# Delivery of the first routing-root sets to the expert units: source of the loads, and the semaphores and counts that go with it

A Trainium2 kernel in raw Bass, reviewed for correctness before it was run.

## The reference

~~~python
import numpy as np
import jax
import jax.numpy as jnp
def _softmax(x, axis=-1):
    return jax.nn.softmax(x, axis=axis)
def _gelu(x):
    return jax.nn.gelu(x, approximate=True)
def _silu(x):
    return jax.nn.silu(x)
def _sigmoid(x):
    return jax.nn.sigmoid(x)
def _layernorm(x, axis=-1, eps=1e-05):
    m = jnp.mean(x, axis=axis, keepdims=True)
    v = jnp.var(x, axis=axis, keepdims=True)
    return (x - m) / jnp.sqrt(v + eps)
def _scatter_add(tgt, idx, src, axis=0):
    return tgt.at[idx].add(src)
def _segment_sum(src, seg, n):
    return jax.ops.segment_sum(src, seg, n)
kernel_name = 'mk_decoder_postln_d1_seqx_r8_e9cbe8'
def setup_inputs(seed: int=0):
    np.random.seed(seed)
    _w = jnp.asarray
    def _rec_inputs():
        import jax
        import jax.numpy as jnp
        _rk = jax.random.key(seed)
        x = -0.0002928 + 1 * jax.random.normal(jax.random.fold_in(_rk, 1), (8, 128, 128), jnp.float32)
        _lenS = 128 - jax.random.randint(jax.random.fold_in(_rk, 7), (8,), 0, max(1, 128 // 4) + 1, jnp.int32)
        _lenS2 = 128 - jax.random.randint(jax.random.fold_in(_rk, 8), (8,), 0, max(1, 128 // 4) + 1, jnp.int32)
        _ctx_1024P = jax.random.normal(jax.random.fold_in(_rk, 11), (8, 16, 128), jnp.float32)
        _ctx_1024c = jax.random.dirichlet(jax.random.fold_in(_rk, 511), 0.3 * jnp.ones((16,), jnp.float32), (8, 128))
        _ctx_1024t = jnp.einsum('bsk,bkd->bsd', _ctx_1024c, _ctx_1024P)
        _ctx_1024t = _ctx_1024t * jax.lax.rsqrt(jnp.mean(jnp.square(_ctx_1024t)) + 1e-12) * 0.953939
        ctx_1024 = -1.39393e-06 + 0.999914 * (_ctx_1024t + 0.3 * jax.random.normal(jax.random.fold_in(_rk, 611), (8, 128, 128), jnp.float32))
        return (x, ctx_1024)
    x, ctx_1024 = _rec_inputs()
    def _L0_attn_setup():
        import jax, jax.numpy as jnp
        import numpy as np
        B, N, D = (1, 256, 128)
        H = 16
        HD = D // H
        MAX_REL = 100
        NUM_EMB = 2 * MAX_REL - 1
        NEG = 100000000.0
        def _rel_pos_logits(q_pos, rel_emb):
            L = q_pos.shape[0]
            pad_len = max(L - MAX_REL, 0)
            start = max(MAX_REL - L, 0)
            padded = jnp.pad(rel_emb, ((0, 0), (pad_len, pad_len), (0, 0)))
            used = padded[:, start:start + 2 * L - 1, :]
            q4 = q_pos.reshape(L, -1, H, HD)
            logits = jnp.einsum('lbhd,hmd->lbhm', q4, used)
            logits = logits.reshape(L, -1, 2 * L - 1)
            if pad_len > 0:
                logits = logits.at[:, :, :pad_len].add(-NEG)
                logits = logits.at[:, :, -pad_len:].add(-NEG)
            bh = logits.shape[1]
            x = jnp.pad(logits, ((0, 0), (0, 0), (0, 1)))
            x = jnp.transpose(x, (1, 0, 2)).reshape(bh, L * 2 * L)
            x = jnp.pad(x, ((0, 0), (0, L - 1)))
            x = x.reshape(bh, L + 1, 2 * L - 1)
            return x[:, :L, L - 1:]
        key = jax.random.key(seed)
        ks = jax.random.split(key, 6)
        x = jax.random.normal(ks[0], (B, N, D), dtype=jnp.float32)
        qkv_w = jax.random.normal(ks[1], (3 * D, D), dtype=jnp.float32) * 0.02
        qkv_b = jnp.zeros((3 * D,), dtype=jnp.float32)
        proj_w = jax.random.normal(ks[2], (D, D), dtype=jnp.float32) * 0.02
        proj_b = jnp.zeros((D,), dtype=jnp.float32)
        rel_emb = jax.random.normal(ks[3], (H, NUM_EMB, HD), dtype=jnp.float32) * HD ** (-0.5)
        return {'x': x, 'qkv_w': qkv_w, 'qkv_b': qkv_b, 'proj_w': proj_w, 'proj_b': proj_b, 'rel_emb': rel_emb}
    _L0_attn_all = _L0_attn_setup()
    _L0_attn_in = {k: v for k, v in _L0_attn_all.items() if k in ('qkv_w', 'qkv_b', 'proj_w', 'proj_b', 'rel_emb')}
    del _L0_attn_all
    def _L0_xattn_setup():
        import jax, jax.numpy as jnp
        import numpy as np
        DIM = 128
        N_HEADS = 16
        HEAD_DIM = DIM // N_HEADS
        key = jax.random.key(seed)
        ks = jax.random.split(key, 7)
        B, S = (2, 256)
        scale = 0.02
        return {'q': jax.random.normal(ks[0], (B, S, DIM), dtype=jnp.float32), 'k': jax.random.normal(ks[1], (B, S, DIM), dtype=jnp.float32), 'v': jax.random.normal(ks[2], (B, S, DIM), dtype=jnp.float32), 'wq': jax.random.normal(ks[3], (DIM, DIM), dtype=jnp.float32) * scale, 'wk': jax.random.normal(ks[4], (DIM, DIM), dtype=jnp.float32) * scale, 'wv': jax.random.normal(ks[5], (DIM, DIM), dtype=jnp.float32) * scale, 'wo': jax.random.normal(ks[6], (DIM, DIM), dtype=jnp.float32) * scale}
    _L0_xattn_all = _L0_xattn_setup()
    _L0_xattn_in = {k: v for k, v in _L0_xattn_all.items() if k in ('wq', 'wk', 'wv', 'wo')}
    del _L0_xattn_all
    def _L0_ffn_setup():
        import jax, jax.numpy as jnp
        import numpy as np
        H = 128
        E = 64
        K = 8
        G = 8
        TOPK_GROUP = 4
        I_MOE = 64
        I_SHARED = 256
        SCALE = 2.5
        def relu2(x):
            return jnp.square(jax.nn.relu(x))
        def _route(xf, router_w, correction_bias):
            T = xf.shape[0]
            logits = xf @ router_w.T
            scores = jax.nn.sigmoid(logits)
            sfc = scores + correction_bias[None, :]
            grp = sfc.reshape(T, G, E // G)
            top2, _ = jax.lax.top_k(grp, 2)
            group_scores = top2.sum(-1)
            _, gidx = jax.lax.top_k(group_scores, TOPK_GROUP)
            gmask = jnp.zeros((T, G), sfc.dtype).at[jnp.arange(T)[:, None], gidx].set(1.0)
            emask = jnp.repeat(gmask, E // G, axis=1)
            masked = jnp.where(emask > 0, sfc, 0.0)
            _, tidx = jax.lax.top_k(masked, K)
            tw = jnp.take_along_axis(scores, tidx, axis=1)
            tw = tw / (tw.sum(-1, keepdims=True) + 1e-20)
            return (tidx, tw * SCALE)
        key = jax.random.key(seed)
        ks = jax.random.split(key, 7)
        x = jax.random.normal(ks[0], (2, 128, H), dtype=jnp.float32)
        router_w = jax.random.normal(ks[1], (E, H), dtype=jnp.float32) * 0.02
        correction_bias = jax.random.normal(ks[2], (E,), dtype=jnp.float32) * 0.01
        up_w = jax.random.normal(ks[3], (E, H, I_MOE), dtype=jnp.float32) * 0.02
        down_w = jax.random.normal(ks[4], (E, I_MOE, H), dtype=jnp.float32) * 0.02
        shared_up_w = jax.random.normal(ks[5], (H, I_SHARED), dtype=jnp.float32) * 0.02
        shared_down_w = jax.random.normal(ks[6], (I_SHARED, H), dtype=jnp.float32) * 0.02
        return {'x': x, 'router_w': router_w, 'correction_bias': correction_bias, 'up_w': up_w, 'down_w': down_w, 'shared_up_w': shared_up_w, 'shared_down_w': shared_down_w}
    _L0_ffn_all = _L0_ffn_setup()
    _L0_ffn_in = {k: v for k, v in _L0_ffn_all.items() if k in ('router_w', 'correction_bias', 'up_w', 'down_w', 'shared_up_w', 'shared_down_w')}
    del _L0_ffn_all
    return {'x': x, 'ctx_1024': ctx_1024, 'L0_attn_qkv_w': _L0_attn_in['qkv_w'], 'L0_attn_qkv_b': _L0_attn_in['qkv_b'], 'L0_attn_proj_w': _L0_attn_in['proj_w'], 'L0_attn_proj_b': _L0_attn_in['proj_b'], 'L0_attn_rel_emb': _L0_attn_in['rel_emb'], 'L0_xattn_wq': _L0_xattn_in['wq'], 'L0_xattn_wk': _L0_xattn_in['wk'], 'L0_xattn_wv': _L0_xattn_in['wv'], 'L0_xattn_wo': _L0_xattn_in['wo'], 'L0_ffn_router_w': _L0_ffn_in['router_w'], 'L0_ffn_correction_bias': _L0_ffn_in['correction_bias'], 'L0_ffn_up_w': _L0_ffn_in['up_w'], 'L0_ffn_down_w': _L0_ffn_in['down_w'], 'L0_ffn_shared_up_w': _L0_ffn_in['shared_up_w'], 'L0_ffn_shared_down_w': _L0_ffn_in['shared_down_w']}
def reference(x, ctx_1024, L0_attn_qkv_w, L0_attn_qkv_b, L0_attn_proj_w, L0_attn_proj_b, L0_attn_rel_emb, L0_xattn_wq, L0_xattn_wk, L0_xattn_wv, L0_xattn_wo, L0_ffn_router_w, L0_ffn_correction_bias, L0_ffn_up_w, L0_ffn_down_w, L0_ffn_shared_up_w, L0_ffn_shared_down_w):
    import jax
    import jax.numpy as jnp
    def _L0_attn_ref(x, qkv_w, qkv_b, proj_w, proj_b, rel_emb):
        import jax, jax.numpy as jnp
        import numpy as np
        B, N, D = (1, 256, 128)
        H = 16
        HD = D // H
        MAX_REL = 100
        NUM_EMB = 2 * MAX_REL - 1
        NEG = 100000000.0
        def _rel_pos_logits(q_pos, rel_emb):
            L = q_pos.shape[0]
            pad_len = max(L - MAX_REL, 0)
            start = max(MAX_REL - L, 0)
            padded = jnp.pad(rel_emb, ((0, 0), (pad_len, pad_len), (0, 0)))
            used = padded[:, start:start + 2 * L - 1, :]
            q4 = q_pos.reshape(L, -1, H, HD)
            logits = jnp.einsum('lbhd,hmd->lbhm', q4, used)
            logits = logits.reshape(L, -1, 2 * L - 1)
            if pad_len > 0:
                logits = logits.at[:, :, :pad_len].add(-NEG)
                logits = logits.at[:, :, -pad_len:].add(-NEG)
            bh = logits.shape[1]
            x = jnp.pad(logits, ((0, 0), (0, 0), (0, 1)))
            x = jnp.transpose(x, (1, 0, 2)).reshape(bh, L * 2 * L)
            x = jnp.pad(x, ((0, 0), (0, L - 1)))
            x = x.reshape(bh, L + 1, 2 * L - 1)
            return x[:, :L, L - 1:]
        b, n, d = x.shape
        qkv = x @ qkv_w.T + qkv_b
        qkv = qkv.reshape(b, n, 3, H, HD).transpose(2, 0, 3, 1, 4)
        q, k, v = (qkv[0], qkv[1], qkv[2])
        scale = 1.0 / np.sqrt(HD).astype(np.float32)
        logits = jnp.einsum('bhqd,bhkd->bhqk', q, k) * scale
        q_pos = jnp.transpose(q, (0, 2, 1, 3)).reshape(n, b * H, HD)
        pos = _rel_pos_logits(q_pos, rel_emb).reshape(b, H, n, n)
        probs = jax.nn.softmax(logits + pos, axis=-1)
        out = jnp.einsum('bhqk,bhkd->bhqd', probs, v)
        out = jnp.transpose(out, (0, 2, 1, 3)).reshape(b, n, d)
        return out @ proj_w.T + proj_b
    def _L0_xattn_ref(q, k, v, wq, wk, wv, wo):
        import jax, jax.numpy as jnp
        import numpy as np
        DIM = 128
        N_HEADS = 16
        HEAD_DIM = DIM // N_HEADS
        B, S, _ = q.shape
        H, D = (N_HEADS, HEAD_DIM)
        xq = (q @ wq.T).reshape(B, S, H, D).transpose(0, 2, 1, 3)
        xk = (k @ wk.T).reshape(B, S, H, D).transpose(0, 2, 1, 3)
        xv = (v @ wv.T).reshape(B, S, H, D).transpose(0, 2, 1, 3)
        scores = jnp.einsum('bhqd,bhkd->bhqk', xq, xk) / jnp.sqrt(jnp.float32(D))
        causal = jnp.tril(jnp.ones((S, S), dtype=bool))
        scores = jnp.where(causal, scores, -jnp.inf)
        attn = jax.nn.softmax(scores.astype(jnp.float32), axis=-1).astype(xq.dtype)
        out = jnp.einsum('bhqk,bhkd->bhqd', attn, xv)
        out = out.transpose(0, 2, 1, 3).reshape(B, S, H * D)
        return out @ wo.T
    def _L0_ffn_ref(x, router_w, correction_bias, up_w, down_w, shared_up_w, shared_down_w):
        import jax, jax.numpy as jnp
        import numpy as np
        H = 128
        E = 64
        K = 8
        G = 8
        TOPK_GROUP = 4
        I_MOE = 64
        I_SHARED = 256
        SCALE = 2.5
        def relu2(x):
            return jnp.square(jax.nn.relu(x))
        def _route(xf, router_w, correction_bias):
            T = xf.shape[0]
            logits = xf @ router_w.T
            scores = jax.nn.sigmoid(logits)
            sfc = scores + correction_bias[None, :]
            grp = sfc.reshape(T, G, E // G)
            top2, _ = jax.lax.top_k(grp, 2)
            group_scores = top2.sum(-1)
            _, gidx = jax.lax.top_k(group_scores, TOPK_GROUP)
            gmask = jnp.zeros((T, G), sfc.dtype).at[jnp.arange(T)[:, None], gidx].set(1.0)
            emask = jnp.repeat(gmask, E // G, axis=1)
            masked = jnp.where(emask > 0, sfc, 0.0)
            _, tidx = jax.lax.top_k(masked, K)
            tw = jnp.take_along_axis(scores, tidx, axis=1)
            tw = tw / (tw.sum(-1, keepdims=True) + 1e-20)
            return (tidx, tw * SCALE)
        B, S, Hd = x.shape
        xf = x.reshape(-1, Hd)
        T = xf.shape[0]
        tidx, tw = _route(xf.astype(jnp.float32), router_w, correction_bias)
        combine = jnp.zeros((T, E), xf.dtype).at[jnp.arange(T)[:, None], tidx].add(tw.astype(xf.dtype))
        def body(acc, ew):
            wu, wd, c = ew
            return (acc + c[:, None] * (relu2(xf @ wu) @ wd), None)
        routed, _ = jax.lax.scan(body, jnp.zeros_like(xf), (up_w, down_w, combine.T))
        shared = relu2(xf @ shared_up_w) @ shared_down_w
        return (routed + shared).reshape(B, S, Hd)
    x = _layernorm(x + _L0_attn_ref(x, L0_attn_qkv_w, L0_attn_qkv_b, L0_attn_proj_w, L0_attn_proj_b, L0_attn_rel_emb), axis=-1)
    x = _layernorm(x + _L0_xattn_ref(x, ctx_1024, ctx_1024, L0_xattn_wq, L0_xattn_wk, L0_xattn_wv, L0_xattn_wo), axis=-1)
    x = _layernorm(x + _L0_ffn_ref(x, L0_ffn_router_w, L0_ffn_correction_bias, L0_ffn_up_w, L0_ffn_down_w, L0_ffn_shared_up_w, L0_ffn_shared_down_w), axis=-1)
    return x
_drawn_inputs = setup_inputs
def setup_inputs(seed=0):
    import zlib
    import numpy as np
    out = dict(_drawn_inputs(seed))
    spreads = {'L0_attn_qkv_b': (0.0, 0.317), 'L0_attn_proj_b': (0.0, 0.1)}
    factors = {'L0_attn_qkv_w': 8.0,
     'L0_attn_rel_emb': 8.0,
     'L0_xattn_wq': 8.0,
     'L0_xattn_wk': 8.0,
     'L0_ffn_router_w': 6.981,
     'L0_ffn_correction_bias': 8.0,
     'L0_ffn_up_w': 7.047,
     'L0_ffn_down_w': 6.476,
     'L0_ffn_shared_up_w': 3.175,
     'L0_ffn_shared_down_w': 2.931}
    for name, (base, spread) in spreads.items():
        noise = np.random.default_rng([zlib.crc32(name.encode()), seed]).standard_normal(out[name].shape)
        drawn = base * np.exp(spread * noise) if base else spread * noise
        out[name] = jnp.asarray(drawn.astype(out[name].dtype))
    for name, factor in factors.items():
        out[name] = (out[name] * factor).astype(out[name].dtype)
    return out
~~~

## The kernel before

This version passed the check below.

Parts that the change does not touch are left out, as marked.

~~~python
from contextlib import ExitStack
import concourse.bass as bass
from concourse import mybir
F32 = mybir.dt.float32
BF16 = mybir.dt.bfloat16
F16 = mybir.dt.float16
F32R = mybir.dt.float32r
ALU = mybir.AluOpType
ACT = mybir.ActivationFunctionType
AX = mybir.AxisListType
NB, L, D = 8, 128, 128
H, HD = 16, 8
NG, GH = 4, 4
MAX_REL = 100
NREL = 2 * MAX_REL - 1
REL0 = L - MAX_REL
NEG = 1.0e8
CAUSAL = -1.0e30
SCALE = float(HD) ** -0.5
EPS = 1e-5
TINY = 1e-18
E, TOPK, EG, TOPG = 64, 8, 8, 4
ES = E // EG
IM = 64
NPAIR = E // 2
NSH = 2
ROUTE_SCALE = 2.5
HB = 4
HT = HB * L
NV = HD + 1
NU = NB * NG
STAGES = 2 * NU
LT = 2
LV = LT + 1
MOE0 = STAGES + 1
CH = NPAIR + NSH
ROOTS, ROOT_RING = 2, 5
ROOT_SETS = NPAIR // ROOTS
EARLY = ROOTS
LD = 4
STEPS = MOE0 + 2 * CH + LD
R = LD + 1
PARTS = 15
GATHERED, BACK, TURN, PROJ, LOG, NORM, TOKENS, USE = 6, 8, 9, 10, 11, 12, 13, 14
BATCHES = [(range(0, 2), 1.9), (range(2, 4), 2.7), (range(4, 6), 1.4), (range(6, 8), 1.4)]
ROUTE0 = [NG * (NB + seqs[-1]) + USE + 1 for seqs, _ in BATCHES]
ROUTE0[2] = NG * (2 * NB - 1) + TURN + 1
ROUTE0[3] = ROUTE0[2] + int((PARTS - 2) / BATCHES[2][1]) + 2
PART_AT = (0, 0, 0, 1, 1, 1, 1, 2, 2, 3, 3, 3, 4, 4, 5)
def part_step(q, part):
    if q < 2:
        return ROUTE0[q] + PART_AT[part]
    return ROUTE0[q] + int(min(part, PARTS - 2) / BATCHES[q][1]) + (part == PARTS - 1)
ROOTS_AT = [part_step(q, PARTS - 1) for q in range(len(BATCHES))]
CT = [ROOTS_AT[1] + 1, ROOTS_AT[3] + 1]
def at_step(s, offset):
    B, rest = divmod(s - offset, NG)
    return B if rest == 0 and 0 <= B < 2 * NB else None
REPS = 4
ROWS = REPS * HD
RING = 3
REST2 = 2 * NB
BS, BX, BP, BO, BM, BN = (1, 4, 0), 2, (3, 7), 5, 6, 7
BH = (0, 1, 3, 4)
PREP_BANKS = [0, 1, 2, 3, 4, 6, 7]
WARM, HELD = 4, 5
TASKS = (["w_self", "x0", "x1", "q0", "q1", "rel", "k0", "k1", "v0", "v1", "w_cross", "ctx0", "ctx1",
          "vc0", "vc1", "w_router"]
         + [f"bias{n}" for n in range(L // 4)]
         + ["kc0", "kc1"])
def by_vector(task):
    if task.startswith("bias"):
        i = 4 * int(task[4:])
        return i < REL0 or i >= MAX_REL
    return task in ("w_self", "rel", "v0", "v1")
def out_count(task, vector):
    return sum(by_vector(t) == vector for t in TASKS[:TASKS.index(task) + 1])
def piece(n):
    size = 2 * E * IM // NB
    return n // (NB // 2), slice(n % (NB // 2) * size, (n % (NB // 2) + 1) * size)
def expert_weights(w_parts, way, c):
    per_piece = 2 * NPAIR // NB
    cols = slice(c % per_piece * 128, (c % per_piece + 1) * 128)
    return [w_parts[:, way * NB // 2 + c // per_piece, part, cols] for part in range(2)]
def h_bank(k):
    return (0, 1)[k % 2] if k < NSH + EARLY else BH[k % len(BH)]
def early_bank(c):
    return (3, 4)[c % 2]
def loads_of(n):
    return n // ROOT_RING + 1 - (n % ROOT_RING < EARLY // ROOTS)
def units_before(sets):
    f, m = sets // ROOT_SETS, sets % ROOT_SETS
    return f * CH + (NSH + m * ROOTS if m else 0)
def probs_by_vector(U):
    return U % 4 != 3 if U < NU else U % 4 == 0 and U < STAGES - 3 * NG
def shifted_by_vector(U):
    return NU <= U < NU + 4 * NG and U % 2 == 1
def head_of(g, h4):
    return 4 * h4 + g
def probs_copied(U):
    v = probs_by_vector(U)
    return v, sum(probs_by_vector(n) == v for n in range(U + 1))
def decoder_layer(nc, x, ctx_in, qkv_w, qkv_b, proj_w, proj_b, rel_emb, wq, wk, wv, wo,
                  router_w, corr, up_w, down_w, sh_up, sh_down, out):
    with ExitStack() as ctx:
        def sb(name, shape, dt=F32):
            return ctx.enter_context(nc.sbuf_tensor(name, shape, dt))
        def sem(name):
            return ctx.enter_context(nc.semaphore(name))
        ps = [ctx.enter_context(nc.psum_tensor(f"bank{n}", [128, 512], F32)) for n in range(8)]
        with ExitStack() as first:
            def sb1(name, shape, dt=F32):
                return first.enter_context(nc.sbuf_tensor(name, shape, dt))
            pos = sb1("pos", [128, H * NB, L])
            k_t = sb1("k_t", [128, NB * L])
            ctx_t = sb1("ctx_t", [128, NB * L])
            w_raw = sb1("w_raw", [128, 4, D])
            wc_raw = sb1("wc_raw", [128, 4, D])
            spread = sb1("spread", [128, 2 * 32 * 128])
        q_spread = spread[:, :].rearrange("p (r i n) -> p r i n", r=2, i=32)
        w_parts = sb("w_parts", [128, NB, 2, 2 * E * IM // NB], F32R)
        x2_hi = sb("x2_hi", [128, NB * L], F32R)
        x2_lo = sb("x2_lo", [128, NB * L], F32R)
        sh_hi = sb("sh_hi", [128, 2, NSH * 128], F32R)
        sh_lo = sb("sh_lo", [128, 2, NSH * 128], F32R)
        with ExitStack() as second:
            def sb2(name, shape, dt=F32):
                return second.enter_context(nc.sbuf_tensor(name, shape, dt))
            incoming = sb2("incoming", [128, 2, 2 * E * IM // NB])
            probs = sb2("probs", [128, 3, 512])
            probs_t = sb2("probs_t", [128, 3, 512])
# ... lines 132 to 138 left out
            q_stk1 = sb2("q_stk1", [128, NG, L], F32R)
        roots = sb("roots", [128, ROOT_RING, ROOTS, HT])
        scaled = sb("scaled", [128, 3, HT])
        unit = sb("unit", [128, 3, HT])
        unit_hi = sb("unit_hi", [128, R, HT], F32R)
        unit_lo = sb("unit_lo", [128, R, HT], F32R)
        ident = sb("ident", [128, 128])
        pick = sb("pick", [E, EARLY, 128])
        identb = sb("identb", [128, 128], BF16)
        head_mask = sb("head_mask", [128, H])
# ... lines 149 to 176 left out
        q_dram, qc_dram = (nc.dram_tensor(f"{n}_dram", (2, D, NB * L), F32, kind="Internal").ap() for n in ("q", "qc"))
        k_dram, kc_dram = (nc.dram_tensor(f"{n}_dram", (REPS, D, NB * L), F32, kind="Internal").ap() for n in ("k", "kc"))
# ... lines 179 to 211 left out
        root = sb("root", [128, HB, E])
        root_t = q_lo[0:E, :]
        tiny_col = sb("tiny_col", [128, 1])
        root_dram = nc.dram_tensor("root_dram", (E, NB * L), F32, kind="Internal").ap()
        y_t = sb("y_t", [128, HT])
        y_res = sb("y_res", [128, HB, D])
        y_stats = sb("y_stats", [128, HB, 6])
# ... lines 219 to 225 left out
        ident_made = sem("ident_made")
        masks_made = sem("masks_made")
        consts_made = sem("consts_made")
        pads_made = sem("pads_made")
        xb_made = sem("xb_made")
        pool_chain = sem("pool_chain")
        shared_high = sem("shared_high")
        w_high = sem("w_high")
        w_split = sem("w_split")
        lo_ready = sem("lo_ready")
        zeroed = sem("zeroed")
        k_split = sem("k_split")
        q_split = sem("q_split")
        qc_split = sem("qc_split")
        k_kept = sem("k_kept")
        q_kept = sem("q_kept")
        q_high = sem("q_high")
        k_high = sem("k_high")
        qc_kept = [sem(f"qc_kept{n}") for n in range(2)]
        kc_kept = sem("kc_kept")
        stack_here = [sem(f"stack_here{r}") for r in range(RING)]
        task_done = sem("task_done")
        scores_ready = sem("scores_ready")
        probst_ready = sem("probst_ready")
        pv_done = sem("pv_done")
        back_ready = sem("back_ready")
        ont_ready = sem("ont_ready")
        proj_ready = sem("proj_ready")
        xt_ready = sem("xt_ready")
        q_ready = sem("q_ready")
        logit_ready = sem("logit_ready")
        ct_ready = sem("ct_ready")
        root_spread = sem("root_spread")
        root_copied = sem("root_copied")
        h_ready = sem("h_ready")
        roots_kept = sem("roots_kept")
        roots_here = [sem(f"roots_here{n}") for n in range(ROOT_RING)]
        down_done = sem("down_done")
        y_ready = sem("y_ready")
        yback_ready = sem("yback_ready")
        bank_zero = sem("bank_zero")
        out_v = sem("out_v")
        heads_made = sem("heads_made")
        rel_ordered = sem("rel_ordered")
        bias_ordered = sem("bias_ordered")
        bias_col = sem("bias_col")
        spread_ready = sem("spread_ready")
        v_chain = sem("v_chain")
        max_ready = sem("max_ready")
        pt_out_v = sem("pt_out_v")
        on_ready = sem("on_ready")
        mom_ready = sem("mom_ready")
        x_norm = sem("x_norm")
        exp_read = sem("exp_read")
        one_made = sem("one_made")
        sig_made = sem("sig_made")
        biased_made = sem("biased_made")
        keep_made = sem("keep_made")
        masked_made = sem("masked_made")
        chosen_made = sem("chosen_made")
        weight_made = sem("weight_made")
        wrec_made = sem("wrec_made")
        comb_made = sem("comb_made")
        root_made = sem("root_made")
        comb_ready = sem("comb_ready")
        root_ready = sem("root_ready")
        root_newton = sem("root_newton")
        hi_ready = sem("hi_ready")
        x2_split = sem("x2_split")
        ymom_ready = sem("ymom_ready")
        y_done = sem("y_done")
        half_copied = sem("half_copied")
        half_back = sem("half_back")
# ... lines 299 to 342 left out
        def _(sp):
# ... lines 344 to 361 left out
            sp.dma_start(shared[:, 1, :].rearrange("p (c d) -> p c d", c=NSH),
                         sh_down.rearrange("(c i) d -> i c d", c=NSH)).then_inc(ld["sdn"], 16)
            def keep(store, parts, what, cols, kept):
                for part in parts:
                    sp.dma_start(store[part, :, cols], what[:, cols]).then_inc(kept, 16)
            def gather(B):
                b, r = B % NB, B % RING
                cols = slice(b * L, (b + 1) * L)
                if B >= RING:
                    sp.wait_ge(scores_ready, NG * (B - RING + 1))
                queries, keys = (q_dram, k_dram) if B < NB else (qc_dram, kc_dram)
                for rep in range(2):
                    sp.dma_start(q_stk[r][rep * 64:(rep + 1) * 64, :, :].bitcast(F32),
                                 queries[:, :, cols].rearrange("s (d h g) t -> (s d h) g t", h=GH, g=NG))\
                        .then_inc(stack_here[r], 16)
                for h4 in range(GH):
                    sp.dma_start(k_bd[r][h4::GH, :, h4, :].bitcast(F32),
                                 keys[:, :, cols].rearrange("s (d h g) t -> h (s d) g t", h=GH, g=NG)[h4])\
                        .then_inc(stack_here[r], 16)
            def load_piece(n):
                if n >= 2:
                    sp.wait_ge(w_split, n - 1)
                way, cols = piece(n)
                if way == 0:
                    sp.dma_start(incoming[:, n % 2, :].rearrange("p (e i) -> p e i", i=IM),
                                 up_w[cols.start // IM:cols.stop // IM].rearrange("e d i -> d e i"))\
                        .then_inc(ld[f"piece{n % 2}"], 16)
                else:
                    sp.dma_start(incoming[:, n % 2, :].rearrange("p (c d) -> p c d", d=D),
                                 down_w.rearrange("(c e) i d -> (e i) c d", e=2)[:, cols.start // D:cols.stop // D])\
                        .then_inc(ld[f"piece{n % 2}"], 16)
            every = slice(0, NB * L)
# ... lines 394 to 400 left out
            keep(k_dram, (2, 3), k_t, every, k_kept)
            sp.wait_ge(q_kept, 16 * 2)
            sp.wait_ge(k_kept, 16 * REPS)
            sp.wait_ge(zeroed, 2)
            gather(0)
            gather(1)
            sp.wait_ge(zeroed, 3)
            gather(2)
            load_piece(0)
            load_piece(1)
            for B in range(RING, 2 * NB):
                if B == NB:
                    sp.wait_ge(kc_kept, 16 * REPS)
                if B >= NB:
                    sp.wait_ge(qc_kept[B % 2], 16 * 2 * ((B - NB) // 2 + 1))
                gather(B)
                if 2 <= B - 2 < NB:
                    load_piece(B - 2)
                if B == RING:
                    sp.wait_ge(k_split, 3)
                    keep(kc_dram, (0, 1), k_hi, every, kc_kept)
                if B == RING + 1:
                    keep(kc_dram, (2, 3), kc_t, every, kc_kept)
                if 0 <= B - 6 < NB:
                    b = B - 6
                    cols = slice(b * L, (b + 1) * L)
                    sp.wait_ge(qc_split, 2 * (b + 1))
                    keep(qc_dram, (0,), q_hi, cols, qc_kept[b % 2])
                    keep(qc_dram, (1,), q_lo, cols, qc_kept[b % 2])
            for f in range(2):
                cols = slice(f * HT, (f + 1) * HT)
                sp.wait_ge(ct_out, f + 1)
                sp.dma_start(root_dram[:, cols], root_t[:, cols]).then_inc(roots_kept, 16)
                if f == 0:
                    sp.wait_ge(w_split, NB)
                    sp.wait_ge(pv_done, STAGES)
                sp.wait_ge(roots_kept, 16 * (f + 1))
                for m in range(ROOT_SETS):
                    n = f * ROOT_SETS + m
                    if n < EARLY // ROOTS:
                        continue
                    if n >= ROOT_RING:
                        sp.wait_ge(scaled_ready, units_before(n - ROOT_RING + 1))
                    some = root_dram[2 * ROOTS * m:2 * ROOTS * (m + 1), cols].rearrange("(c e) t -> e c t", e=2)
                    for e in range(2):
                        sp.dma_start(roots[e * IM:(e + 1) * IM, n % ROOT_RING], some[e].partition_broadcast(IM))\
                            .then_inc(roots_here[n % ROOT_RING], 16)
            def store(first, size):
                sp.dma_start(out[first:first + size].rearrange("b i d -> i b d"),
                             y_out[:, first:first + size, :]).then_inc(stored, 16)
            sp.wait_ge(y_done, 1)
            store(0, HB)
            for p in range(2):
                sp.wait_ge(half_done[p], 1)
                store(HB + 2 * p, 2)
            sp.wait_ge(stored, 48)
        @block.gpsimd
        def _(pool):
            chain = [0]
            def link(ins):
                chain[0] += 1
                ins.then_inc(pool_chain, 1)
                pool.wait_ge(pool_chain, chain[0])
            link(nc.gpsimd.memset(ident[:, :], 0.0))
            nc.gpsimd.affine_select(out=ident[:, :], in_=ident[:, :], compare_op=ALU.not_equal, fill=1.0,
                                    base=0, pattern=[[-1, 128]], channel_multiplier=1).then_inc(ident_made, 1)
            pool.wait_ge(ident_made, 1)
            nc.gpsimd.tensor_copy(identb[:, :], ident[:, :]).then_inc(pads_made, 1)
            nc.gpsimd.memset(tiny_col[:, :], TINY).then_inc(pads_made, 1)
            nc.gpsimd.memset(rel_t[:, :], 0.0).then_inc(pads_made, 1)
            nc.gpsimd.memset(v_aug[:, :, :, :, HD:NV], 1.0).then_inc(pads_made, 1)
            link(nc.gpsimd.memset(rel_mask[:, :], 0.0))
            link(nc.gpsimd.affine_select(out=rel_mask[:, :], in_=rel_mask[:, :], compare_op=ALU.is_ge, fill=-NEG,
                                         base=MAX_REL - 1, pattern=[[1, L]], channel_multiplier=-1))
            nc.gpsimd.affine_select(out=rel_mask[:, :], in_=rel_mask[:, :], compare_op=ALU.is_ge, fill=-NEG,
                                    base=MAX_REL - 1, pattern=[[-1, L]], channel_multiplier=1).then_inc(masks_made, 1)
            link(nc.gpsimd.memset(causal[:, :], 0.0))
            nc.gpsimd.affine_select(out=causal[:, :], in_=causal[:, :], compare_op=ALU.is_ge, fill=CAUSAL,
                                    base=0, pattern=[[-1, L]], channel_multiplier=1).then_inc(consts_made, 1)
            nc.gpsimd.memset(eps_col[:, :], EPS).then_inc(consts_made, 1)
            nc.gpsimd.memset(gscore[:, :, 8:16], -3.0e38).then_inc(consts_made, 1)
            nc.gpsimd.memset(glist[:, :, TOPG:8], -3.0e38).then_inc(consts_made, 1)
            nc.gpsimd.tensor_copy(pick[:, :, :].rearrange("p c (e n) -> p (c e) n", e=2),
                                  ident[0:E, 0:2 * EARLY].unsqueeze(2).broadcast_to([E, 2 * EARLY, IM]))\
                .then_inc(consts_made, 1)
            pool.wait_ge(spread_ready, 2)
# ... lines 487 to 494 left out
            nc.gpsimd.tensor_tensor(x_tok[:, :, :], x_tok[:, :, :],
                                    pb_row[:, :].unsqueeze(1).broadcast_to([128, NB, D]), ALU.add).then_inc(xb_made, 1)
            pool.wait_ge(task_done, TASKS.index(f"bias{L // 4 - 1}") + 1)
            nc.gpsimd.memset(k_bd2[:, :, :, :].bitcast(F32), 0.0).then_inc(zeroed, 1)
# ... lines 499 to 503 left out
            for B in range(2 * NB):
                if 0 <= B - 3 < NB:
                    b = B - 3
                    cols = slice(b * L, (b + 1) * L)
                    pool.wait_ge(qc_out, b + 1)
                    if b == 0:
                        pool.wait_ge(q_kept, 16 * 2)
                    nc.gpsimd.tensor_copy(q_hi[:, cols].bitcast(F32R), q_t[:, cols]).then_inc(qc_split, 1)
                    pool.wait_ge(qc_split, 2 * b + 1)
                    nc.gpsimd.tensor_tensor(q_lo[:, cols].bitcast(F32R), q_t[:, cols], q_hi[:, cols], ALU.subtract)\
                        .then_inc(qc_split, 1)
                if B == 0:
# ... lines 516 to 527 left out
            def tokens_low(b):
                cols = slice(b * L, (b + 1) * L)
                pool.wait_ge(xt_out, NB + b + 1)
                nc.gpsimd.tensor_tensor(x2_lo[:, cols], x2_t[:, cols], x2_hi[:, cols],
                                        ALU.subtract).then_inc(x2_split, 1)
            def route_share(q):
# ... lines 534 to 540 left out
                nc.gpsimd.tensor_tensor(biased[:, at, :], score[:, at, :],
                                        corr_row[:, :].unsqueeze(1).broadcast_to([128, size, E]), ALU.add)\
                    .then_inc(biased_made, 1)
                pool.wait_ge(keep_made, q + 1)
                pool.wait_ge(biased_made, q + 1)
                nc.gpsimd.tensor_tensor(masked[:, at, :].rearrange("p n (g e) -> p (n g) e", g=EG),
                                        biased[:, at, :].rearrange("p n (g e) -> p (n g) e", g=EG),
                                        gkeep[:, at, :].rearrange("p n g -> p (n g)").unsqueeze(2)
                                        .broadcast_to([128, size * EG, ES]), ALU.mult).then_inc(masked_made, 1)
                pool.wait_ge(chosen_made, q + 1)
                nc.gpsimd.tensor_tensor(weight[:, at, :], score[:, at, :], chosen[:, at, :], ALU.mult)\
# ... lines 552 to 554 left out
                nc.gpsimd.tensor_tensor(comb[:, at, :], weight[:, at, :],
                                        wrec[:, at].unsqueeze(2).broadcast_to([128, size, E]), ALU.mult)\
                    .then_inc(comb_made, 1)
                base, inverse = first_root_tiles(q)
# ... lines 559 to 581 left out
        def _(pe):
# ... lines 583 to 588 left out
            def transposes(task, blocks, rows=128):
                start(task)
                for n, src in enumerate(blocks):
                    cols = src.shape[0]
                    last = nc.tensor.transpose(bank_of(task)[:, n * 128:n * 128 + cols], src, ident[0:cols, 0:cols])
                last.then_inc(task_done, 1)
            def project(task, w, src, half):
                start(task)
                nc.tensor.matmul(bank_of(task)[:, :], w, src[:, half * HT:(half + 1) * HT],
                                 start=True, stop=True).then_inc(task_done, 1)
            def values(task, w, src, half):
# ... lines 600 to 664 left out
            def scores(U):
# ... lines 666 to 673 left out
                if U < NU:
                    for h4 in range(GH):
                        row = b * H + head_of(g, h4)
                        nc.tensor.matmul(bank[:, h4 * L:(h4 + 1) * L], pos[:, row, :], ident[:, :],
                                         start=(h4 == 0), stop=False, is_transpose=True, skip_group_check=True)
                else:
                    for n in range(2 if U >= STAGES - 2 * NG else 1):
                        nc.tensor.matmul(bank[:, :].rearrange("p (h j) -> p h j", h=GH), identb[:, :],
                                         causal[:, :].unsqueeze(1).broadcast_to([128, GH, L]), start=True, stop=False,
                                         skip_group_check=True)
                nc.tensor.matmul(bank[:, :], q_stk[r][:, g, :], k_bd[r][:, g].rearrange("p h j -> p (h j)"),
# ... lines 685 to 742 left out
            def turn_weights(f):
                if f == 0:
                    pe.wait_ge(exp_done, STAGES - 2)
                    for n in range(HELD):
                        nc.tensor.matmul(ps[4][:, :].rearrange("p (h j) -> p h j", h=GH), identb[:, :],
                                         causal[:, :].unsqueeze(1).broadcast_to([128, GH, L]), start=True, stop=True)
                pe.wait_ge((root_made, root_ready)[f], 2)
                for n in range(HB):
# ... lines 751 to 772 left out
            def spread_root(c):
# ... lines 774 to 779 left out
                nc.tensor.matmul(ps[early_bank(c)][:, :],
                                 pick[:, c, :], root_t[:, 0:HT], start=True, stop=True).then_inc(root_spread, 1)
            def expert_down(k):
                f, c = k // CH, k % CH - NSH
# ... lines 784 to 839 left out
        def _(act):
# ... lines 841 to 850 left out
            for keys in (k_bd0, k_bd1):
                nc.scalar.mul(keys[:, :, :, :].rearrange("p g h j -> p (g h) j"),
                              ident[:, :].unsqueeze(1).broadcast_to([128, NG * GH, L]), 0.0).then_inc(zeroed, 1)
            nc.scalar.copy(x_t[:, 0:HT], done("x0")).then_inc(out_a, 1)
            nc.scalar.copy(x_t[:, HT:], done("x1")).then_inc(out_a, 1)
            act.wait_ge(bias_col, 1)
            link(nc.scalar.copy(qkvb_col[:, :], ps[5][:, 0:2]))
            nc.scalar.activation(q_t[:, 0:HT], done("q0"), ACT.Identity, bias=qkvb_col[:, 0:1]).then_inc(out_a, 1)
            nc.scalar.activation(q_t[:, HT:], done("q1"), ACT.Identity, bias=qkvb_col[:, 0:1]).then_inc(out_a, 1)
            link(nc.scalar.mul(kb_col[:, :], qkvb_col[:, 1:2], SCALE))
            for f in range(2):
# ... lines 862 to 866 left out
            nc.scalar.copy(wc_t[:, 2:4, :].rearrange("p c d -> p (c d)"), done("w_cross")[:, 2 * D:4 * D])\
                .then_inc(out_a, 1)
            nc.scalar.copy(ctx_t[:, 0:HT], done("ctx0")).then_inc(out_a, 1)
            nc.scalar.copy(ctx_t[:, HT:], done("ctx1")).then_inc(out_a, 1)
            for f in range(2):
                nc.scalar.copy(v_aug[:, 1, f * HB:(f + 1) * HB, :, 0:HD].rearrange("p b h d -> p (b h) d"),
# ... lines 873 to 881 left out
            act.wait_ge(k_kept, 16 * REPS)
            nc.scalar.mul(kc_t[:, 0:HT], done("kc0"), SCALE).then_inc(out_a, 1)
            nc.scalar.mul(kc_t[:, HT:], done("kc1"), SCALE).then_inc(out_a, 1)
            act.wait_ge(consts_made, 4)
            def exps(U):
# ... lines 887 to 944 left out
            def weights_out(f):
                act.wait_ge(ct_ready, f + 1)
                if f == 0:
                    for n in range(2):
                        act.wait_ge(qc_kept[n], 16 * 2 * (NB // 2))
                nc.scalar.mul(root_t[:, f * HT:(f + 1) * HT], ps[(4, BN)[f]][0:E, :], (0.5, 1.0)[f]).then_inc(ct_out, 1)
            def first_roots(q):
                seqs = BATCHES[q][0]
# ... lines 953 to 958 left out
            def root_out(c):
                if c == 0:
                    act.wait_ge(w_split, NB)
                act.wait_ge(root_spread, c + 1)
                nc.scalar.copy(roots[:, c // ROOTS, c % ROOTS], ps[early_bank(c)][:, :]).then_inc(root_copied, 1)
            def squares(k):
                act.wait_ge(scaled_ready, k + 1)
# ... lines 966 to 978 left out
            for s in range(STEPS):
# ... lines 980 to 1000 left out
                if 0 <= k < 2 * CH:
                    squares(k)
                if 0 <= k + 1 - NSH < EARLY:
                    root_out(k + 1 - NSH)
                if k == CH + LD:
# ... lines 1006 to 1021 left out
        def _(dve):
# ... lines 1023 to 1066 left out
            def values_out(half):
                nc.vector.tensor_tensor(v_aug[:, 0, half * HB:(half + 1) * HB, :, 0:HD],
                                        done(f"v{half}").rearrange("p (b h d) -> p b h d", b=HB, h=H),
                                        vb_row[:, :].rearrange("p (h d) -> p h d", h=H).unsqueeze(1)
                                        .broadcast_to([128, HB, H, HD]), ALU.add).then_inc(out_v, 1)
            def bias_out(n):
                nc.vector.tensor_tensor(pos_rows(n), done(f"bias{n}").rearrange("p (i h b) -> p h b i", i=4, h=H),
                                        rel_mask[:, 4 * n:4 * n + 4].unsqueeze(1).unsqueeze(1)
                                        .broadcast_to([128, H, NB, 4]), ALU.add).then_inc(out_v, 1)
            dve.wait_ge(out_a, out_count("q0", False))
            spread_queries(0)
# ... lines 1078 to 1092 left out
            def maxima(U):
# ... lines 1094 to 1097 left out
                if shifted_by_vector(U):
                    link(nc.vector.tensor_reduce(neg_max[:, U % 4, :], s4, AX.X, ALU.max, negate=True))
                    dve.wait_ge(probst_ready, U - 2)
                    nc.vector.tensor_tensor(probs[:, U % 3, :].rearrange("p (h j) -> p h j", h=GH), s4,
                                            neg_max[:, U % 4, :].unsqueeze(2).broadcast_to([128, GH, L]), ALU.add)\
                        .then_inc(max_ready, 1)
                else:
# ... lines 1105 to 1111 left out
            def normalise(B):
# ... lines 1113 to 1117 left out
                nc.vector.tensor_tensor(o_norm[:, B % 2, :].rearrange("p (h g d) -> p g h d", h=GH, g=NG),
                                        o[:, :, 0:HD].rearrange("p (g h) d -> p g h d", g=NG),
                                        rden[:, B % 2, :].rearrange("p (g h) -> p g h", g=NG).unsqueeze(3)
                                        .broadcast_to([128, NG, GH, HD]), ALU.mult).then_inc(on_ready, 1)
            def residual(B):
                dve.wait_ge(proj_ready, B + 1)
# ... lines 1124 to 1129 left out
            def layer_norm(B):
                dve.wait_ge(rstd_ready, B + 1)
                dst = (x1_tok if B < NB else x2_tok)[:, B % NB, :]
                nc.vector.scalar_tensor_tensor(dst, res[:, B % 2, :], moments[:, B % 2, 0:1],
                                               rstd[:, B % 2, :].broadcast_to([128, D]),
                                               ALU.subtract, ALU.mult).then_inc(x_norm, 1)
            def route(q, part):
# ... lines 1137 to 1158 left out
                if part == 2 and not shared_out:
                    mark(nc.vector.tensor_tensor(biased[:, all_n, :], sig,
                                                 corr_row[:, :].unsqueeze(1).broadcast_to([128, size, E]), ALU.add))
                if 3 <= part < 7:
                    for n in range(first, first + size):
# ... lines 1164 to 1177 left out
                if part == 9:
# ... lines 1179 to 1183 left out
                    mark(nc.vector.tensor_tensor(
                        masked[:, all_n, :].rearrange("p n (g e) -> p (n g) e", g=EG),
                        biased[:, all_n, :].rearrange("p n (g e) -> p (n g) e", g=EG),
                        keep.rearrange("p n g -> p (n g)").unsqueeze(2).broadcast_to([128, size * EG, ES]),
                        ALU.mult))
                if part == 10:
# ... lines 1190 to 1207 left out
                    else:
                        link(nc.vector.tensor_tensor(weighted, sig, chosen[:, all_n, :], ALU.mult))
                    mark(nc.vector.tensor_reduce(sums, weighted, AX.X, ALU.add))
                if part == 13:
                    if shared_out:
                        link(nc.vector.tensor_scalar(wsum1[:, all_n], sums, 1e-20, 1.0 / ROUTE_SCALE, ALU.add, ALU.mult))
                        nc.vector.reciprocal(wrec[:, all_n], wsum1[:, all_n]).then_inc(wrec_made, 1)
                        return
                    link(nc.vector.tensor_scalar(wsum1[:, all_n], sums, 1e-20, None, ALU.add))
                    link(nc.vector.reciprocal(wrec[:, all_n], wsum1[:, all_n]))
                    if q >= 2:
                        dve.wait_ge(root_newton, q)
                    for n in range(size):
                        last = nc.vector.tensor_scalar(comb[:, first + n, :], weighted[:, n, :],
                                                       wrec[:, first + n:first + n + 1], ROUTE_SCALE,
                                                       ALU.mult, ALU.mult)
                    last.then_inc(comb_ready, 1)
                if part == 14 and not shared_out:
                    base, inverse = first_root_tiles(q)
                    dve.wait_ge(root_newton, q + 1)
                    link(nc.vector.tensor_tensor(root_sum[:, all_n, :], comb[:, all_n, :], inverse, ALU.mult))
                    link(nc.vector.tensor_tensor(total, root_sum[:, all_n, :], base, ALU.add))
                    if q >= 2:
                        dve.wait_ge(ct_ready, 1)
                    nc.vector.scalar_tensor_tensor(root[:, all_n, :], total, 0.5, chosen[:, all_n, :],
                                                   ALU.mult, ALU.mult).then_inc(root_ready, 1)
            def units(k):
                f, c = k // CH, k % CH - NSH
                dve.wait_ge(h_ready, k + 1)
                if k >= 3:
                    dve.wait_ge(hi_ready, k - 2)
                h = ps[h_bank(k)][:, :]
                if c >= 0:
                    n = f * ROOT_SETS + c // ROOTS
                    if n < EARLY // ROOTS:
                        dve.wait_ge(root_copied, c + 1)
                    else:
                        dve.wait_ge(roots_here[n % ROOT_RING], 32 * loads_of(n))
                    ins = nc.vector.scalar_tensor_tensor(scaled[:, k % 3], h, 0.0, roots[:, n % ROOT_RING, c % ROOTS],
                                                         ALU.max, ALU.mult)
                else:
                    ins = nc.vector.tensor_scalar(scaled[:, k % 3], h, 0.0, None, ALU.max)
                ins.then_inc(scaled_ready, 1)
            def y_residual(f, part):
                if part == 1:
                    for n in range(HB):
                        last = nc.vector.bn_stats(y_stats[:, n, :], y_res[:, n, :])
                    link(last)
                    for n in range(HB):
                        last = nc.vector.bn_aggr(y_mom[:, n, :], y_stats[:, n, :])
                    last.then_inc(ymom_ready, 1)
                    return
                dve.wait_ge(yback_ready, f + 1)
                link(nc.vector.tensor_tensor(y_res[:, :, :].rearrange("p n d -> p (n d)"), ps[BM][:, :],
                                             x2_tok[:, f * HB:(f + 1) * HB, :].rearrange("p n d -> p (n d)"), ALU.add))
            def y_norm(f):
                dve.wait_ge(yrstd_ready, f + 1)
                for n in range(HB):
                    last = nc.vector.tensor_scalar(y_out[:, f * HB + n, :], y_res[:, n, :], y_mom[:, n, 0:1],
                                                   y_rstd[:, n:n + 1], ALU.subtract, ALU.mult)
                last.then_inc(y_done, 1)
            for s in range(STEPS):
                k = s - MOE0
                if s < STAGES:
                    maxima(s)
                if at_step(s, BACK) is not None:
                    normalise(at_step(s, BACK))
                if 0 <= s - LT < STAGES and probs_by_vector(s - LT):
                    probs_out(s - LT)
                if at_step(s, NORM) is not None:
                    layer_norm(at_step(s, NORM))
                if at_step(s, PROJ) is not None:
                    residual(at_step(s, PROJ))
# ... lines 1281 to 1312 left out
_INS = ["x", "ctx_1024", "L0_attn_qkv_w", "L0_attn_qkv_b", "L0_attn_proj_w", "L0_attn_proj_b", "L0_attn_rel_emb",
        "L0_xattn_wq", "L0_xattn_wk", "L0_xattn_wv", "L0_xattn_wo", "L0_ffn_router_w", "L0_ffn_correction_bias",
        "L0_ffn_up_w", "L0_ffn_down_w", "L0_ffn_shared_up_w", "L0_ffn_shared_down_w"]
def kernel(**inputs):
# ... lines 1317 to 1322 left out
    for name in _INS:
        a = _np.ascontiguousarray(inputs[name])
        arrays[f"in_{name}"] = a
        args.append(nc.dram_tensor(f"in_{name}", a.shape, _mybir.dt.from_np(a.dtype), kind="ExternalInput").ap())
    args.append(nc.dram_tensor("out_0", (NB, L, D), F32, kind="ExternalOutput").ap())
# ... lines 1328 to 1331 left out
~~~

## The change

The change shortens the path from the transposed routing roots to the first expert units. Sets 1 and 2 no longer wait for the round trip through `root_dram`. The sync queue broadcasts each needed row of `root_t` from SBUF straight into 64 partitions of the `roots` ring, while the store to DRAM runs alongside. Later sets still come from DRAM, and `loads_of` is lowered for the slots whose first fill is now counted on `roots_direct`.

~~~diff
--- before.py
+++ after.py
@@ -36,8 +36,9 @@
 CH = NPAIR + NSH
 ROOTS, ROOT_RING = 2, 5
 ROOT_SETS = NPAIR // ROOTS
 EARLY = ROOTS
+DIRECT = 2
 LD = 4
 STEPS = MOE0 + 2 * CH + LD
 R = LD + 1
 PARTS = 15
@@ -86,9 +87,9 @@
     return (0, 1)[k % 2] if k < NSH + EARLY else BH[k % len(BH)]
 def early_bank(c):
     return (3, 4)[c % 2]
 def loads_of(n):
-    return n // ROOT_RING + 1 - (n % ROOT_RING < EARLY // ROOTS)
+    return n // ROOT_RING + 1 - (n % ROOT_RING < EARLY // ROOTS + DIRECT)
 def units_before(sets):
     f, m = sets // ROOT_SETS, sets % ROOT_SETS
     return f * CH + (NSH + m * ROOTS if m else 0)
 def probs_by_vector(U):
@@ -258,8 +259,9 @@
         root_spread = sem("root_spread")
         root_copied = sem("root_copied")
         h_ready = sem("h_ready")
         roots_kept = sem("roots_kept")
+        roots_direct = sem("roots_direct")
         roots_here = [sem(f"roots_here{n}") for n in range(ROOT_RING)]
         down_done = sem("down_done")
         y_ready = sem("y_ready")
         yback_ready = sem("yback_ready")
@@ -433,15 +435,26 @@
                 sp.dma_start(root_dram[:, cols], root_t[:, cols]).then_inc(roots_kept, 16)
                 if f == 0:
                     sp.wait_ge(w_split, NB)
                     sp.wait_ge(pv_done, STAGES)
-                sp.wait_ge(roots_kept, 16 * (f + 1))
+                if f == 1:
+                    sp.wait_ge(roots_kept, 16 * 2)
                 for m in range(ROOT_SETS):
                     n = f * ROOT_SETS + m
                     if n < EARLY // ROOTS:
                         continue
                     if n >= ROOT_RING:
                         sp.wait_ge(scaled_ready, units_before(n - ROOT_RING + 1))
+                    if n < EARLY // ROOTS + DIRECT:
+                        for c in range(ROOTS):
+                            for e in range(2):
+                                row = 2 * ROOTS * m + 2 * c + e
+                                sp.dma_start(roots[e * IM:(e + 1) * IM, n % ROOT_RING, c],
+                                             root_t[row:row + 1, cols].unsqueeze(1).broadcast_to([1, IM, HT]))\
+                                    .then_inc(roots_direct, 16)
+                        continue
+                    if n == EARLY // ROOTS + DIRECT:
+                        sp.wait_ge(roots_kept, 16)
                     some = root_dram[2 * ROOTS * m:2 * ROOTS * (m + 1), cols].rearrange("(c e) t -> e c t", e=2)
                     for e in range(2):
                         sp.dma_start(roots[e * IM:(e + 1) * IM, n % ROOT_RING], some[e].partition_broadcast(IM))\
                             .then_inc(roots_here[n % ROOT_RING], 16)
@@ -1240,8 +1253,10 @@
                 if c >= 0:
                     n = f * ROOT_SETS + c // ROOTS
                     if n < EARLY // ROOTS:
                         dve.wait_ge(root_copied, c + 1)
+                    elif n < EARLY // ROOTS + DIRECT:
+                        dve.wait_ge(roots_direct, 16 * 2 * ROOTS * (n - EARLY // ROOTS + 1))
                     else:
                         dve.wait_ge(roots_here[n % ROOT_RING], 32 * loads_of(n))
                     ins = nc.vector.scalar_tensor_tensor(scaled[:, k % 3], h, 0.0, roots[:, n % ROOT_RING, c % ROOTS],
                                                          ALU.max, ALU.mult)
~~~

## The check

The check is the build for the chip, then a run in the instruction-level simulator with its race detector on. The run must end, and the outputs must be finite and agree with the reference within bounds. The ways it can end:

A. it passes
B. a data race: two accesses to the same memory (SBUF, PSUM or DRAM) that nothing orders, a PSUM bank conflict among them
C. a semaphore race: a wait that different increments can meet, or an increment or clear that is not ordered with a wait and can change what the wait sees
D. deadlock or hang: instructions wait on each other for ever, whether the build finds the cycle, the simulator stops, or the run times out
E. NaN or inf turns up in an output or on the way
F. wrong values: finite, but they differ from the reference by more than the check allows
G. a read of memory that was never written or still holds another tile's data, or an access out of bounds
H. the build refuses the kernel: no space, an operand or instruction that the hardware rules do not allow, or a check of the builder such as low-precision accumulation
I. the chip stops the program with an error

## The review, before the run

**Set and row arithmetic.** `EARLY // ROOTS` is 1 and `DIRECT` is 2, so set 0 still comes from PE and ACT, sets 1 and 2 are direct, and sets 3 and up come from DRAM. The old view `"(c e) t -> e c t"` puts row `4m + 2c + e` at half `e`, place `c`. The new `row = 2 * ROOTS * m + 2 * c + e` is the same row. Safe.

**`roots_here` counts.** Slots 0, 1 and 2 get their first counted load at sets 5, 6 and 7, where `loads_of` gives 2 - 1 = 1. Sets 3 and 4 give 1, and set 8 gives 2. Each wait of `32 * loads_of(n)` matches two DMAs of 16 per load. Safe.

**`roots_kept`.** The wait for 16 moves to n = 3, before the first read of `root_dram`. The second store is issued after that wait on the same engine, and f = 1 waits for 32. Safe.

**`root_t` as a DMA source.** `ct_out` reaches f + 1 before any direct DMA is issued. `weights_out(1)` writes columns 512 to 1023, while the direct sets read columns 0 to 511. Safe in the code shown.

**The `roots` memory.** It lies where the tensors of `second` were. `sp.wait_ge(w_split, NB)` and `sp.wait_ge(pv_done, STAGES)` still stand before the first direct DMA. Dropping the `roots_kept` wait removes no ordering against those older tensors. Refills of slots 1 and 2 at sets 6 and 7 wait for `scaled_ready` at 6 and 8, which are the units that use sets 1 and 2.

**Shapes.** The destination is `[64, 512]` and the source is `[1, 64, 512]` with a zero step in the middle dimension. Element counts agree, and the source takes its one partition from dim 0. The other DMAs shown have equal ranks on both sides, so a strict shape check in the builder is a small risk. Both sides are F32, and no destination element is named twice.

**`roots_direct`.** This place deserves the least trust. Set 1 issues four DMAs of 16 (64) and set 2 issues four more (128 in all). Nothing on SP separates them: for n < 5 there is no `scaled_ready` wait, and the `continue` goes straight to the next set. All eight can be in flight on one semaphore.

DVE waits for `16 * 2 * ROOTS * (n - EARLY // ROOTS + 1)`, which is 64 for set 1 and 128 for set 2. The value 128 is the full total and is sound. The value 64 is a partial total: any 64 of the 128 single increments can meet it. For example, 60 from set 1 and 4 from set 2 would release DVE with part of slot 1 still unwritten.

The Trainium skill, "DMA: Bandwidth & Descriptors", says that DMA completion is not FIFO per issuing engine, and that two DMAs in flight on one semaphore can satisfy the earlier one's wait too soon. It asks for one semaphore per in-flight slot. Sharing the SP queue therefore does not order the two sets.

The rest of the kernel keeps that rule. `stack_here` and `roots_here` have one semaphore per slot, and `qc_kept` and `piece` have two each. Each of those is reused only after its former count has been consumed. `q_kept`, `k_kept`, `kc_kept` and `stored` are waited on at full totals. `roots_direct` is the only one seen with an intermediate wait while later increments are already queued.

A race detector should object to the wait for 64. It may instead report the unordered DMA write and DVE read of `roots` slot 1. In a simulator that completes the queue in order, the numbers would probably still be right.

**Deadlock and numerics.** The DMAs supply every count that is waited for, and the arithmetic is unchanged.

Chances: A 14%, B 8%, C 64%, D 1%, E 1%, F 2%, G 2%, H 7%, I 1%.

Forecast: C

## The result

The version failed with a semaphore race.

~~~text
SemaphoreRace: DVE (I-4837) waits for semaphore $159 roots_direct >= 64, which can be met by SP (I-249) (incremented it to 16), SP (I-250) (incremented it to 32), SP (I-251) (incremented it to 48), SP (I-252) (incremented it to 64) and also by SP (I-253) (incremented it to 80), SP (I-254) (incremented it to 96), SP (I-255) (incremented it to 112), SP (I-256) (incremented it to 128): on hardware the wait may pass after either.
~~~

## The repair

A later version passed the same check. Against the failing version:

~~~diff
--- before.py
+++ after.py
@@ -254,19 +254,19 @@
         proj_ready = sem("proj_ready")
         xt_ready = sem("xt_ready")
         q_ready = sem("q_ready")
         logit_ready = sem("logit_ready")
         ct_ready = sem("ct_ready")
         root_spread = sem("root_spread")
         root_copied = sem("root_copied")
         h_ready = sem("h_ready")
         roots_kept = sem("roots_kept")
-        roots_direct = sem("roots_direct")
+        roots_direct = [sem(f"roots_direct{n}") for n in range(DIRECT)]
         roots_here = [sem(f"roots_here{n}") for n in range(ROOT_RING)]
         down_done = sem("down_done")
         y_ready = sem("y_ready")
         yback_ready = sem("yback_ready")
         bank_zero = sem("bank_zero")
         out_v = sem("out_v")
         heads_made = sem("heads_made")
         rel_ordered = sem("rel_ordered")
         bias_ordered = sem("bias_ordered")
@@ -444,19 +444,19 @@
                         continue
                     if n >= ROOT_RING:
                         sp.wait_ge(scaled_ready, units_before(n - ROOT_RING + 1))
                     if n < EARLY // ROOTS + DIRECT:
                         for c in range(ROOTS):
                             for e in range(2):
                                 row = 2 * ROOTS * m + 2 * c + e
                                 sp.dma_start(roots[e * IM:(e + 1) * IM, n % ROOT_RING, c],
                                              root_t[row:row + 1, cols].unsqueeze(1).broadcast_to([1, IM, HT]))\
-                                    .then_inc(roots_direct, 16)
+                                    .then_inc(roots_direct[n - EARLY // ROOTS], 16)
                         continue
                     if n == EARLY // ROOTS + DIRECT:
                         sp.wait_ge(roots_kept, 16)
                     some = root_dram[2 * ROOTS * m:2 * ROOTS * (m + 1), cols].rearrange("(c e) t -> e c t", e=2)
                     for e in range(2):
                         sp.dma_start(roots[e * IM:(e + 1) * IM, n % ROOT_RING], some[e].partition_broadcast(IM))\
                             .then_inc(roots_here[n % ROOT_RING], 16)
             def store(first, size):
                 sp.dma_start(out[first:first + size].rearrange("b i d -> i b d"),
@@ -1249,19 +1249,19 @@
                 dve.wait_ge(h_ready, k + 1)
                 if k >= 3:
                     dve.wait_ge(hi_ready, k - 2)
                 h = ps[h_bank(k)][:, :]
                 if c >= 0:
                     n = f * ROOT_SETS + c // ROOTS
                     if n < EARLY // ROOTS:
                         dve.wait_ge(root_copied, c + 1)
                     elif n < EARLY // ROOTS + DIRECT:
-                        dve.wait_ge(roots_direct, 16 * 2 * ROOTS * (n - EARLY // ROOTS + 1))
+                        dve.wait_ge(roots_direct[n - EARLY // ROOTS], 16 * 2 * ROOTS)
                     else:
                         dve.wait_ge(roots_here[n % ROOT_RING], 32 * loads_of(n))
                     ins = nc.vector.scalar_tensor_tensor(scaled[:, k % 3], h, 0.0, roots[:, n % ROOT_RING, c % ROOTS],
                                                          ALU.max, ALU.mult)
                 else:
                     ins = nc.vector.tensor_scalar(scaled[:, k % 3], h, 0.0, None, ALU.max)
                 ins.then_inc(scaled_ready, 1)
             def y_residual(f, part):
                 if part == 1:
~~~

## Why

**The fault.** The change gives the direct loads one semaphore, `roots_direct = sem("roots_direct")`, and lets both direct sets count on it. With `EARLY // ROOTS` = 1 and `DIRECT` = 2 the direct sets are n = 1 and n = 2. Each set runs `for c in range(ROOTS)` and `for e in range(2)`, so it issues four DMAs, each ending in `.then_inc(roots_direct, 16)`.

On SP nothing separates the two sets. The only wait in the loop ahead of the direct branch is under `if n >= ROOT_RING`, which is 5. The branch ends in `continue`, so SP goes from the last DMA of set 1 to the first DMA of set 2. All eight DMAs can be in flight at once.

DVE waits for `16 * 2 * ROOTS * (n - EARLY // ROOTS + 1)`, which is 64 for set 1 and 128 for set 2. The value 64 is meant to say that the four DMAs of set 1 have landed. The semaphore cannot say that, because set 2 adds to the same count without waiting for anybody.

The message shows exactly these numbers. It lists eight SP instructions that bring the semaphore to values from 16 up to 128. Counted in the order the loop issues them, the four that reach 64 are set 1 and the four from 80 to 128 are set 2. The tool objects that `roots_direct >= 64` can be met by either group. The wait for 128 is not named in the message; it is the total of all eight DMAs, so no partial mix can meet it.

**The repair.** Three edits work together:

- `roots_direct = [sem(f"roots_direct{n}") for n in range(DIRECT)]` makes one semaphore per direct set.
- `.then_inc(roots_direct[n - EARLY // ROOTS], 16)` sends the four increments of a set to its own semaphore.
- `dve.wait_ge(roots_direct[n - EARLY // ROOTS], 16 * 2 * ROOTS)` waits for 64, which is now everything that semaphore ever receives.

This is a cure and not a silencing of the check. Each wait now asks for a full total that only its own four DMAs can make, so it passes only when all of that set's data has landed. SP still issues all eight DMAs back to back, so the overlap is kept.

**Lines that have nothing to do with it.** The later version keeps these as they were, and it passed:

- the `root_t` source with its broadcast;
- the row number `2 * ROOTS * m + 2 * c + e`;
- the new `loads_of`;
- the move of the `roots_kept` wait to n = 3, and the `if f == 1` wait for 32.

**What the evidence does not settle.** DVE executes the wait for 64 twice, for c = 2 and c = 3, and the message does not say which of the two I-4837 is. The output values of the failing version are not shown. A version with a wait on SP between the two sets was not run.

## On a chip

It could do harm on a chip: DVE could pass the wait for 64 on a mix of both sets' increments and multiply by bytes of `roots` slot 1 that have not been written yet, giving wrong expert outputs with no error. This rests on the Trainium skill, "DMA: Bandwidth & Descriptors", which says that a DMA's engines finish independently and reports stale partitions on trn2 when two DMAs in flight shared a semaphore. This kernel was not run on a chip.

## The review in hindsight

The review named both the cause and the letter. The step that decided it was to ask of `roots_direct` not only whether the totals agree but what SP has already issued when DVE waits: "Nothing on SP separates them: for n < 5 there is no `scaled_ready` wait, and the `continue` goes straight to the next set."

From there it separated the two waits, taking 128 as the full total and therefore sound, and 64 as a partial total that increments of the later set can help to meet. The message lists the same eight increments and the same wait.

Comparing with the kernel's other semaphores also helped. `roots_here` and `stack_here` have one semaphore per slot, and the repair gives `roots_direct` the same form. The places it closed as safe, such as the row number, `loads_of` and `roots_kept`, stand unchanged in the version that passed. Its small doubt about the unequal ranks of the broadcast DMA is answered by that version too.

## What to carry to other kernels

When a change adds DMAs that count on one semaphore, list every increment that can be issued before each wait passes. A wait below that total can be met by the wrong increments even if all the DMAs sit on one queue, since the queue does not order their completion. Check that each group awaited separately either has its own semaphore and is awaited at its full total, or that the issuing engine waits for the former group's full count, or for a signal that an engine sends after it has waited for that count, before it issues the next group.
